# Three graph message-passing layers and a continuous-filter convolution over edges

A Trainium2 kernel in raw Bass, and a series of changes to it. Each change is traced through the code, then its result is given.

Three layers run over 208 groups of 512 edges: the pool gathers rows of `B_d` by index into `G`, SP loads a window of a bf16 table into `A3`, the PE expands that window with one-hot matrices, the vector engine adds, ACT applies the activation, and the PE sums messages into `PO`, from which the vector engine accumulates into `agg`. Between layers, node chunks of 512 columns pass through small matmuls, and `split_A` with the pool's `third_part` forms the next `A3_d` table as three bf16 parts. After the third layer the kernel adds `xN`, normalises, and counts and places edges by source bucket of 128 nodes. A filter stage then forms edge products, scatters them to DRAM in sorted order, and a final pass sums and projects them. Each engine follows its own program, and counted semaphores order every shared buffer, slot and PSUM bank.

## The inputs

The reference program's inputs, by name, type and shape:

~~~text
x: float32 [6250, 128]
src: int32 [106250]
dst: int32 [106250]
edge_attr_20: float32 [106250, 20]
edge_weight: float32 [106250]
L0_gnn_phi_w1: float32 [3, 256, 256]
L0_gnn_phi_b1: float32 [3, 256]
L0_gnn_phi_w2: float32 [3, 256, 128]
L0_gnn_phi_b2: float32 [3, 128]
L0_gnn_psi_w1: float32 [3, 128, 256]
L0_gnn_psi_b1: float32 [3, 256]
L0_gnn_psi_w2: float32 [3, 256, 128]
L0_gnn_psi_b2: float32 [3, 128]
L0_gnn_proj_w: float32 [128, 128]
L0_gnn_proj_b: float32 [128]
L1_gnn_W_in2f: float32 [128, 128]
L1_gnn_W_f1: float32 [20, 128]
L1_gnn_b_f1: float32 [128]
L1_gnn_W_f2: float32 [128, 128]
L1_gnn_b_f2: float32 [128]
L1_gnn_W_o1: float32 [128, 128]
L1_gnn_b_o1: float32 [128]
L1_gnn_W_o2: float32 [128, 128]
L1_gnn_b_o2: float32 [128]
~~~

## The kernel

This version passes the check below. Parts that the changes do not touch are left out, as marked.

~~~python
import numpy as np
import concourse.bass as bass
from concourse import mybir
from contextlib import ExitStack
F32 = mybir.dt.float32
BF16 = mybir.dt.bfloat16
I32 = mybir.dt.int32
ALU = mybir.AluOpType
ACT = mybir.ActivationFunctionType
P = 128
NODES, EDGES, D, H, RBF, LAYERS = 6250, 106250, 128, 256, 20, 3
TILES = 4
GROUP = TILES * P
UNROLL = 4
GROUPS = -(-EDGES // (GROUP * UNROLL)) * UNROLL
AHEAD = 4
TABLE = (GROUPS + AHEAD) * TILES
WIN = 42
WIN3 = 3 * WIN
CHUNK = 512
CHUNKS = -(-NODES // CHUNK)
NPAD = CHUNK * CHUNKS
CT = CHUNK // P
NB = -(-NODES // P)
STEP = 8
STEPS = GROUPS * TILES // STEP
SORTED = -(-(GROUPS * TILES + NB) // (TILES * UNROLL)) * TILES * UNROLL
TAIL = SORTED - GROUPS * TILES
SPARE = SORTED + NB
ROW = D + 1
LOG2 = float(np.log(2.0))
EPS = 1e-5
FULL_TILES, REST = NODES // P, NODES % P
def build(nc, xT, xN, src, dst, rcut, fT, phi_w1, phi_b1, phi_w2, phi_b2, psi_w1, psi_b1, psi_w2,
          psi_b2, psi_b2_last, proj_w, proj_b, w_in2f, w_f1, b_f1, w_f2, b_f2, w_o1, b_o1, w_o2, b_o2, out):
    ctx = ExitStack()
    with ctx:
        def sb(name, shape, dt=F32):
            return ctx.enter_context(nc.sbuf_tensor(name, shape, dt))
        def ps(name, shape, dt=F32):
            return ctx.enter_context(nc.psum_tensor(name, shape, dt))
        def sem(name):
            return ctx.enter_context(nc.semaphore(name))
        B_d = [nc.dram_tensor(f"B_table{l}", [NPAD, H], F32, kind="Internal").ap() for l in range(LAYERS)]
        A3_d = [nc.dram_tensor(f"A_table{l}", [NPAD * 3, H], BF16, kind="Internal").ap() for l in range(LAYERS)]
        hf3_d = nc.dram_tensor("filter_table", [NPAD * 3, D], BF16, kind="Internal").ap()
        sorted_d = nc.dram_tensor("sorted_messages", [(SPARE + NB) * P, ROW], F32, kind="Internal").ap()
# ... lines 48 to 63 left out
        bf1_col = sb("bf1_col", [P, 1])
        bo1_col = sb("bo1_col", [P, 1])
        bo2_bc = sb("bo2_bc", [P, D])
        bf2_row = sb("bf2_row", [P, D])
        first_row = sb("first_row", [P, P])
        ones = sb("ones", [P, P])
        ident_b = sb("ident_b", [P, P], BF16)
        ident = sb("ident", [P, P])
        iota3 = sb("iota3", [P, WIN3], BF16)
        iota1 = sb("iota1", [P, WIN])
        src_t = sb("src_t", [P, TABLE], I32)
        dst_f = sb("dst_f", [P, TABLE])
        base_i = sb("base_i", [1, GROUPS + AHEAD], I32)
# ... lines 77 to 80 left out
        G = sb("G", [P, UNROLL, TILES * H])
# ... lines 82 to 85 left out
        M = sb("M", [P, 2, TILES * H])
# ... lines 87 to 114 left out
        def part(n, dt=F32):
            at = taken[0]
            taken[0] += n
            assert taken[0] <= 2 * NPAD
            words = zone[:, at:at + n]
            return words if dt == F32 else words.bitcast(dt)
# ... lines 121 to 144 left out
        PX = ps("PX", [P, 4, 512])
        PO = ps("PO", [P, 2, 512])
        PT = ps("PT", [P, 2, 512])
# ... lines 148 to 231 left out
        N_W = 24
# ... lines 233 to 235 left out
        def _(sp):
# ... lines 237 to 260 left out
            def store_tables(n, k):
                for half in range(2):
                    q = (n * CHUNKS + k) * 2 + half
                    r = k * CT + 2 * half
                    sp.wait_ge(s_bev, q + 1)
                    sp.dma_start(B_d[n][bass.ds(r * P, 2 * P), :].rearrange("(t p) f -> p t f", p=P),
                                 Bst[:, half, :, :]).then_inc(s_store[half], 16)
                    sp.wait_ge(s_am, q + 1)
                    sp.wait_ge(s_lo, q + 1)
                    sp.dma_start(A3_d[n][bass.ds(r * P * 3, 2 * P * 3), :].rearrange(
                                     "(t p c) f -> p t (c f)", p=P, c=3),
                                 A3st[:, half, :, :, :].rearrange("p t c f -> p t (c f)")
                                 ).then_inc(s_store[half], 16)
            def stored(eng, n):
                for half in range(2):
                    eng.wait_ge(s_store[half], (n + 1) * CHUNKS * 32)
            def load_window(l, g, u):
                c = l * GROUPS + g
                if not (isinstance(c, int) and c < UNROLL):
                    sp.wait_ge(s_X, c - UNROLL + 1)
                b = sp.value_load(base_i[0:1, bass.ds(g, 1)], min_val=0, max_val=NODES)
                table, width = (A3_d[l], H) if l < LAYERS else (hf3_d, D)
                sp.dma_start(A3[:, u, 0:width], table[bass.ds(b * 3, WIN3), :]).then_inc(s_win[u], 16)
            with nc.allow_non_contiguous_dma(reason="rows of a table"):
# ... lines 285 to 293 left out
                            load_window(l, i * UNROLL + u, u)
                    if l < LAYERS - 1:
                        with sp.Fori(0, CHUNKS, 1) as k:
                            store_tables(l + 1, k)
                sp.wait_ge(s_acc, LAYERS * GROUPS)
                with sp.Fori(0, CHUNKS, 1) as k:
                    sp.wait_ge(s_y, k)
                    sp.dma_start(xres.rearrange("p (t d) -> p t d", d=D),
                                 xN[chunk(k), :].rearrange("(t p) d -> p t d", p=P)).then_inc(s_xres, 16)
                with sp.Fori(0, CHUNKS, 1) as k:
                    sp.wait_ge(s_hlo, k + 1)
                    sp.dma_start(hf3_d[bass.ds(k * CHUNK * 3, CHUNK * 3), :].rearrange(
                                     "(t p c) f -> p t (c f)", p=P, c=3),
                                 H3st.rearrange("p t c f -> p t (c f)")).then_inc(s_xres, 16)
                sp.dma_start(rcut_t, rcut).then_inc(s_rcut, 16)
                sp.wait_ge(s_list, 1)
                with sp.Fori(0, NB + TAIL, 1) as n:
                    tile = sp.value_load(zero_list[0:1, bass.ds(n, 1)], min_val=0, max_val=SPARE + NB - 1)
                    sp.dma_start(sorted_d[bass.ds(tile * P, P), :], zero_rows).then_inc(s_clear, 16)
                def load_f(i, u):
                    g = i * UNROLL + u
                    if not (isinstance(g, int) and g < UNROLL):
                        sp.wait_ge(s_Z, g - UNROLL + 1)
                    sp.dma_start(fbuf[:, u, :], fT[:, bass.ds(g * GROUP, GROUP)]).then_inc(s_f[u], 16)
                sp.wait_ge(s_xres, 32 * CHUNKS)
                sp.wait_ge(s_place, 1)
                for u in range(UNROLL):
                    load_f(0, u)
                    load_window(LAYERS, u, u)
                with sp.Fori(1, GROUPS // UNROLL, 1) as i:
                    for u in range(UNROLL):
                        load_f(i, u)
                        load_window(LAYERS, i * UNROLL + u, u)
                load_f(GROUPS // UNROLL, 0)
                def load_rows(i, u):
                    g = i * UNROLL + u
                    if not (isinstance(g, int) and g < UNROLL):
                        sp.wait_ge(s_seg1, g - UNROLL + 1)
                    sp.dma_start(rows[:, u, :, :], sorted_d[bass.ds(g * GROUP, GROUP), :].rearrange(
                        "(t p) w -> p t w", p=P)).then_inc(s_row[u], 16)
# ... lines 334 to 349 left out
        def _(pool):
            pool.memset(bf2_row[:, :], 0.0).then_inc(s_pool0, 1)
            pool.memset(first_row[:, :], 0.0).then_inc(s_pool0, 1)
            pool.memset(ident[:, :], 0.0).then_inc(s_pool0, 1)
            pool.memset(ones[:, :], 1.0).then_inc(s_pool0, 1)
            pool.iota(iota1[:, :], pattern=[[1, WIN]], base=0, channel_multiplier=0,
                      allow_small_or_imprecise_dtypes=True).then_inc(s_pool0, 1)
            pool.iota(iota3[:, :], pattern=[[1, WIN], [0, 3]], base=0, channel_multiplier=0,
                      allow_small_or_imprecise_dtypes=True).then_inc(s_pool0, 1)
            pool.memset(zeros[:, :], 0.0).then_inc(s_pool0, 1)
            pool.iota(iota_b[:, :], pattern=[[1, NB]], base=0, channel_multiplier=0,
                      allow_small_or_imprecise_dtypes=True).then_inc(s_pool0, 1)
            pool.memset(below[:, :], 1.0).then_inc(s_pool0, 1)
            pool.memset(not_below[:, :], 1.0).then_inc(s_pool0, 1)
# ... lines 364 to 375 left out
            def third_part(n, k):
                for half in range(2):
                    q = (n * CHUNKS + k) * 2 + half
                    pool.wait_ge(s_am, q + 1)
                    pool.tensor_tensor(out=A3st[:, half, :, 2, :], in0=Ar, in1=A3st[:, half, :, 1, :],
                                       op=ALU.subtract).then_inc(s_lo, 1)
            def rows_in_out(l, i):
                for u in range(UNROLL):
                    c = l * GROUPS + i * UNROLL + u
                    if u % 2 == 0:
                        pool.wait_ge(s_idx, l * (GROUPS // 2) + i * 2 + u // 2 + (1 if l < LAYERS else 3))
                    if l < LAYERS and not (isinstance(c, int) and c < UNROLL):
                        pool.wait_ge(s_add, c - UNROLL + 1)
                    if l == LAYERS:
                        pool.wait_ge(s_prod, i * UNROLL + u + 1)
                    pool.reg_add(last_row, row_before, 1)
                    for j in range(TILES):
                        at = bass.IndirectOffsetOnAxis(ap=idx[:, u * TILES + j:u * TILES + j + 1], axis=0)
                        if l < LAYERS:
                            pool.indirect_dma_start(
                                out=G[:, u, j * H:(j + 1) * H], out_offset=None, in_=B_d[l][:, :], in_offset=at,
                                bounds_check=last_row, oob_is_err=False).then_inc(s_G[u], 16)
                        else:
                            pool.indirect_dma_start(
                                out=sorted_d[:, :], out_offset=at, in_=rows[:, u, j, :], in_offset=None,
                                bounds_check=last_row, oob_is_err=False).then_inc(s_G[u], 16)
            with pool.Fori(0, CHUNKS, 1) as k:
                third_part(0, k)
            for l in range(LAYERS):
# ... lines 405 to 409 left out
                if l < LAYERS - 1:
                    with pool.Fori(0, CHUNKS, 1) as k:
# ... lines 412 to 414 left out
                        if l == 0:
                            pool.wait_ge(s_h, CHUNKS + k + 1)
                            pool.tensor_copy(hT[:, chunk(k)], h_b).then_inc(s_keep, 1)
                        third_part(l + 1, k)
            with pool.Fori(0, CHUNKS, 1) as k:
                pool.wait_ge(s_z, (LAYERS - 1) * CHUNKS + k + 1)
                pool.tensor_copy(agg[:, 0, chunk(k)], zeros[:, 0:1].to_broadcast([P, CHUNK])).then_inc(s_zero, 1)
            pool.iota(iota_t, pattern=[[1, SORTED]], base=0, channel_multiplier=0,
                      allow_small_or_imprecise_dtypes=True).then_inc(s_zero, 1)
            pool.memset(zero_rows, 0.0).then_inc(s_zero, 1)
            with pool.Fori(0, CHUNKS, 1) as k:
                pool.wait_ge(s_hs, 3 * k + 3)
                pool.tensor_tensor(out=H3st[:, :, 2, :], in0=xres_t, in1=H3st[:, :, 1, :],
                                   op=ALU.subtract).then_inc(s_hlo, 1)
# ... lines 429 to 434 left out
        def _(act):
# ... lines 436 to 438 left out
            def copy_B(n, k):
                for half in range(2):
                    q = (n * CHUNKS + k) * 2 + half
                    act.wait_ge(s_at, 3 * q + 1)
                    if not (isinstance(q, int) and q < 2):
                        act.wait_ge(s_store[half], (n * CHUNKS + k) * 32)
                    act.activation(Bst[:, half, :, :], tab_bank[half][:, :, H:2 * H], ACT.Copy).then_inc(s_bev, 1)
            def hotT_copy(c, s):
                act.wait_ge(s_tr, c + 1)
                if not (isinstance(c, int) and c < 2):
                    act.wait_ge(s_X, c - 1)
                act.activation(hotT[:, s, :], PTb[s][0:WIN3, 0:GROUP], ACT.Copy).then_inc(s_hotT, 1)
            def edge_step(l, g, u):
                c = l * GROUPS + g
                hotT_copy(c + 1, (u + 1) % 2)
                act.wait_ge(s_add, c + 1)
                act.activation(M[:, u % 2, :], M[:, u % 2, :], ACT.Relu).then_inc(s_M, 1)
# ... lines 456 to 475 left out
            with act.Fori(0, CHUNKS, 1) as k:
                act.wait_ge(s_x1p, k + 1)
                act.activation(m_b, PX[:, 0, :], ACT.Copy).then_inc(s_x1T, 1)
            def softplus_parts(c, s):
                act.wait_ge(s_Z, c + 1)
                act.activation(a_b, PX[:, s, :], ACT.Abs, bias=bf1_col[:, 0:1]).then_inc(s_abs, 1)
                act.wait_ge(s_abs, c + 1)
                act.activation(e_b, a_b, ACT.Exp, scale=-1.0).then_inc(s_exp, 1)
                act.wait_ge(s_exp, c + 1)
                if not (isinstance(c, int) and c < 1):
                    act.wait_ge(s_sp, c)
                act.activation(l_b, e_b, ACT.Ln, bias=1.0).then_inc(s_ln, 1)
            def filter_step(i, u):
                g = i * UNROLL + u
                hotT_copy(LAYERS * GROUPS + g + 1, (u + 1) % 2)
                act.wait_ge(s_X, LAYERS * GROUPS + g + 1)
                if not (isinstance(g, int) and g < 2):
                    act.wait_ge(s_prod, g - 1)
                act.activation(xj_b[:, u % 2, :], PO[:, u % 2, :], ACT.Copy).then_inc(s_xj, 1)
                softplus_parts(g + 1, (u + 1) % 2)
            act.wait_ge(s_place, 1)
            softplus_parts(0, 0)
            for u in range(UNROLL):
                filter_step(0, u)
            with act.Fori(1, GROUPS // UNROLL, 1) as i:
                for u in range(UNROLL):
                    filter_step(i, u)
            with act.Fori(0, CHUNKS, 1) as k:
                act.wait_ge(s_o1, k + 1)
                act.activation(m_b, PX[:, 0, :], ACT.Abs, bias=bo1_col[:, 0:1]).then_inc(s_oa, 1)
                act.wait_ge(s_oa, 3 * k + 1)
                act.activation(t_b, m_b, ACT.Exp, scale=-1.0).then_inc(s_oa, 1)
                act.wait_ge(s_oa, 3 * k + 2)
                act.wait_ge(s_osp, k)
                act.activation(xres, t_b, ACT.Ln, bias=1.0).then_inc(s_oa, 1)
            act.wait_ge(s_var, 2)
            act.activation(std[:, :], veps[:, :], ACT.Sqrt).then_inc(s_std, 1)
        @block.tensor
        def _(pe):
            pe.wait_ge(s_w, 16 * (N_W + 1))
            pe.wait_ge(s_pool0, 14)
            pe.wait_ge(s_c, 3)
            last = pe.matmul(PX[:, 0, 0:GROUPS + AHEAD], first_row[:, :], dst_f[:, 0:TABLE:TILES],
                             start=True, stop=True).then_inc(s_bb, 1)
            def tables(n, k):
                pe.wait_ge(s_h, n * CHUNKS + k + 1)
                for half in range(2):
                    q = (n * CHUNKS + k) * 2 + half
                    if not (isinstance(q, int) and q < 2):
                        pe.wait_ge(s_bev, q - 1)
                        pe.wait_ge(s_am, q - 1)
                    for t in range(2):
                        mm = pe.matmul(tab_bank[half][:, t, :],
                                       h_b[:, (2 * half + t) * P:(2 * half + t + 1) * P],
                                       w1[:, n, :], start=True, stop=True)
                    mm.then_inc(s_tp, 1)
            def transposes(c, s):
                pe.wait_ge(s_hot, c + 1)
                if not (isinstance(c, int) and c < 2):
                    pe.wait_ge(s_hotT, c - 1)
                for j in range(TILES):
                    mm = pe.transpose(PTb[s][0:WIN3, j * P:(j + 1) * P], hot3[:, s, j, :], ident_b[:, :])
                mm.then_inc(s_tr, 1)
            def sum_messages(l, c, s, u4):
                pe.wait_ge(s_M, c + 1)
                if not (isinstance(c, int) and c < 2):
                    pe.wait_ge(s_acc, c - 1)
                for h in range(3 if l == 0 else 2):
                    for j in range(TILES):
                        left = ones[:, :] if h == 2 else M[:, s, j * H + h * P:j * H + (h + 1) * P]
                        mm = pe.matmul(PO[:, s, h * WIN:(h + 1) * WIN], left, hot[:, u4, j, :],
                                       start=(j == 0), stop=(j == TILES - 1))
                mm.then_inc(s_seg, 1)
            def edge_step(l, i, u, first=False):
                c = l * GROUPS + i * UNROLL + u
                pe.wait_ge(s_hotT, c + 1)
                pe.wait_ge(s_win[u], (l * (GROUPS // UNROLL) + i + 1) * 16)
                if not (isinstance(c, int) and c < 2):
                    pe.wait_ge(s_add, c - 1)
                for j in range(TILES):
                    mm = pe.matmul(PX[:, 2 * (u % 2) + j // 2, (j % 2) * H:(j % 2 + 1) * H],
                                   hotT[:, u % 2, j * P:(j + 1) * P], A3[:, u, :], start=True, stop=True)
                mm.then_inc(s_X, 1)
                transposes(c + 1, (u + 1) % 2)
                if not first:
                    sum_messages(l, c - 1, (u - 1) % 2, (u - 1) % UNROLL)
# ... lines 562 to 568 left out
            for l in range(LAYERS):
# ... lines 570 to 577 left out
                with pe.Fori(0, CHUNKS, 1) as k:
# ... lines 579 to 581 left out
                    mm.then_inc(s_z, 1)
                    pe.wait_ge(s_m, kk + 1)
                    for h in range(2):
                        mm = pe.matmul(PX[:, 1 + h, :], v1[:, l, h * P:(h + 1) * P], m_b, start=True, stop=True)
# ... lines 586 to 594 left out
                    else:
# ... lines 596 to 599 left out
                        mm.then_inc(s_v, 1)
                        pe.wait_ge(s_y, k + 1)
                if l < LAYERS - 1:
                    pe.wait_ge(s_bev, 2 * CHUNKS * (l + 2))
                    pe.wait_ge(s_am, 2 * CHUNKS * (l + 2))
            with pe.Fori(0, CHUNKS, 1) as k:
                pe.wait_ge(s_x1, k + 1)
                pe.wait_ge(s_x1T, k)
                for t in range(CT):
                    mm = pe.transpose(PX[:, 0, t * P:(t + 1) * P], x_b[:, t * D:(t + 1) * D], ident[:, :])
                mm.then_inc(s_x1p, 1)
                pe.wait_ge(s_x1T, k + 1)
                pe.wait_ge(s_hs, 3 * k)
                for t in range(CT):
                    mm = pe.matmul(PX[:, 1, t * D:(t + 1) * D], m_b[:, t * P:(t + 1) * P], win2f[:, :],
                                   start=True, stop=True)
                mm.then_inc(s_hf, 1)
            def hidden(g, s, u4, step):
                pe.wait_ge(s_f[u4], (step + 1) * 16)
                if not (isinstance(g, int) and g < 2):
                    pe.wait_ge(s_abs, g - 1)
                    pe.wait_ge(s_q, g - 1)
                pe.matmul(PX[:, s, :], wf1[:, :], fbuf[:, u4, :], start=True, stop=True).then_inc(s_Z, 1)
            pe.wait_ge(s_hs, 3 * CHUNKS)
            pe.wait_ge(s_cnt, NB)
            pe.matmul(PX[:, 0, 0:NB], ones[:, :], many, start=True, stop=True).then_inc(s_tot, 1)
            pe.wait_ge(s_start, 1)
            pe.matmul(PX[:, 1, 0:NB], first_row[:, :], starts, start=True, stop=True, skip_group_check=True)
            pe.matmul(PX[0:NB, 2, 0:1], ends_last, first_row[:, 0:1], start=True, stop=True).then_inc(s_run, 1)
            pe.wait_ge(s_mask, 1)
            for n in range(2):
                mm = pe.matmul(PX[:, 2 + n, 0:SORTED // 2], ones[0:NB, :],
                               M[0:NB, 0, n * (SORTED // 2):(n + 1) * (SORTED // 2)], start=True, stop=True)
            mm.then_inc(s_tb, 1)
            def sort_step(n, s):
                pe.wait_ge(s_ob, n + 1)
                for t in range(STEP):
                    mm = pe.matmul(PX[:, 1, 0:NB], below[:, :], one_bucket[:, s, t, :],
                                   start=False, stop=True, skip_group_check=True)
                mm.then_inc(s_pre, 1)
                pe.wait_ge(s_ps, n + 1)
                for t in range(STEP):
                    mm = pe.matmul(PX[:, 1, 0:NB], not_below[:, :], one_bucket[:, s, t, :],
                                   start=False, stop=True, skip_group_check=True)
                mm.then_inc(s_cum, 1)
            with pe.Fori(0, STEPS // 2, 1) as n:
                for s in range(2):
                    sort_step(n * 2 + s, s)
            def filter_step(i, u):
                g = i * UNROLL + u
                c = LAYERS * GROUPS + g
                if u == UNROLL - 1:
                    hidden(g + 1, 0, 0, i + 1)
                else:
                    hidden(g + 1, (u + 1) % 2, u + 1, i)
                pe.wait_ge(s_hotT, c + 1)
                pe.wait_ge(s_win[u], (LAYERS * (GROUPS // UNROLL) + i + 1) * 16)
                if not (isinstance(g, int) and g < 2):
                    pe.wait_ge(s_xj, g - 1)
                    pe.wait_ge(s_prod, g - 1)
                for j in range(TILES):
                    mm = pe.matmul(PO[:, u % 2, j * D:(j + 1) * D], hotT[:, u % 2, j * P:(j + 1) * P],
                                   A3[:, u, 0:D], start=True, stop=True)
                mm.then_inc(s_X, 1)
                transposes(c + 1, (u + 1) % 2)
                pe.wait_ge(s_sp, g + 1)
                pe.matmul(PX[:, 2 + u % 2, :].rearrange("p (t d) -> p t d", d=D), first_row[:, :],
                          bf2_row[:, :].unsqueeze(1).to_broadcast([P, TILES, D]),
                          start=True, stop=True, skip_group_check=True)
                for j in range(TILES):
                    mm = pe.matmul(PX[:, 2 + u % 2, j * D:(j + 1) * D], sp_b[:, u % 2, j * P:(j + 1) * P],
                                   wf2[:, :], start=False, stop=True, skip_group_check=True)
                mm.then_inc(s_Y, 1)
# ... lines 673 to 675 left out
            with pe.Fori(1, GROUPS // UNROLL, 1) as i:
                for u in range(UNROLL):
                    filter_step(i, u)
            pe.wait_ge(s_prod, GROUPS)
            pe.wait_ge(s_abs, GROUPS + 1)
            pe.wait_ge(s_q, GROUPS + 1)
            def sum_sorted(i, u):
                g = i * UNROLL + u
                pe.wait_ge(s_hot128, g + 1)
                if not (isinstance(g, int) and g < 2):
                    pe.wait_ge(s_acc1, (g - 1) * TILES)
                for j in range(TILES):
                    mm = pe.matmul(PX[:, u % 2, j * P:(j + 1) * P], rows[:, u, j, 0:D], hot128[:, u % 2, j, :],
                                   start=True, stop=True)
                mm.then_inc(s_seg1, 1)
# ... lines 691 to 696 left out
            with pe.Fori(0, CHUNKS, 1) as k:
                pe.matmul(PX[:, 0, :], wo1[:, :], agg[:, 0, chunk(k)], start=True, stop=True).then_inc(s_o1, 1)
                pe.wait_ge(s_osp, k + 1)
                for t in range(CT):
                    mm = pe.matmul(PX[:, 3, t * D:(t + 1) * D], sp_b[:, 0, t * P:(t + 1) * P], wo2[:, :],
# ... lines 702 to 705 left out
        def _(dve):
            dve.wait_ge(s_w, 16 * (N_W + 1))
            dve.wait_ge(s_tab, 48)
            dve.wait_ge(s_pool0, 14)
            dve.tensor_copy(dst_f[:, :], G[:, 0, 0:TABLE].bitcast(I32)).then_inc(s_c, 1)
            dve.tensor_tensor(out=w1[:, :, 0:H], in0=w1[:, :, 0:H], in1=w1[:, :, H:2 * H],
                              op=ALU.subtract).then_inc(s_c, 1)
            dve.tensor_copy(ident_b[:, :], ident[:, :]).then_inc(s_c, 1)
            dve.tensor_copy(idx[:, :], src_t[:, 0:UNROLL * TILES]).then_inc(s_idx, 2)
            dve.wait_ge(s_bb, 1)
            bases = PX[:, 0, 0:GROUPS + AHEAD]
            dve.tensor_copy(base_i[:, :], bases[0:1, :]).then_inc(s_c, 1)
            dve.tensor_copy(G[:, 1, 0:GROUPS + AHEAD], bases).then_inc(s_c, 1)
            dve.wait_ge(s_c, 5)
# ... lines 720 to 724 left out
            def split_A(n, k):
                for half in range(2):
                    tt = n * CHUNKS + k
                    q = tt * 2 + half
                    dve.wait_ge(s_tp, q + 1)
                    dve.tensor_tensor(out=Af, in0=tab_bank[half][:, :, 0:H],
                                      in1=b1_bc[:, n:n + 1, :].to_broadcast([P, 2, H]), op=ALU.add).then_inc(s_at, 1)
                    if not (isinstance(q, int) and q < 2):
                        dve.wait_ge(s_store[half], tt * 32)
                    dve.wait_ge(s_at, q * 3 + 1)
                    dve.tensor_copy(A3st[:, half, :, 0, :], Af).then_inc(s_at, 1)
                    dve.wait_ge(s_at, q * 3 + 2)
                    if not (isinstance(q, int) and q < 1):
                        dve.wait_ge(s_lo, q)
                    dve.tensor_tensor(out=Ar, in0=Af, in1=A3st[:, half, :, 0, :], op=ALU.subtract).then_inc(s_at, 1)
                    dve.wait_ge(s_at, q * 3 + 3)
                    dve.tensor_copy(A3st[:, half, :, 1, :], Ar).then_inc(s_am, 1)
            def build_hot(c, g, s, u4, sums=True):
                if not (isinstance(c, int) and c < 2):
                    dve.wait_ge(s_tr, c - 1)
                if sums and not (isinstance(c, int) and c < UNROLL):
                    dve.wait_ge(s_seg, c - UNROLL + 1)
                for j in range(TILES):
                    col = dst_f[:, bass.ds(g * TILES + j, 1)]
                    if sums:
                        dve.tensor_scalar(hot[:, u4, j, :], iota1[:, :], col, None, ALU.is_equal)
                    last = dve.tensor_scalar(hot3[:, s, j, :], iota3[:, :], col, None, ALU.is_equal)
                last.then_inc(s_hot, 1)
            def accumulate(l, c, g, s):
                dve.wait_ge(s_seg, c + 1)
                if not (isinstance(c, int) and c < 1):
                    dve.wait_ge(s_acc, c)
                n = 3 if l == 0 else 2
                b = dve.value_load(base_i[0:1, bass.ds(g, 1)], min_val=0, max_val=NODES)
                window = agg[:, 0:n, bass.ds(b, WIN)]
                dve.tensor_tensor(out=window, in0=window,
                                  in1=PO[:, s, 0:n * WIN].rearrange("p (h w) -> p h w", w=WIN),
                                  op=ALU.add).then_inc(s_acc, 1)
            def stage(g, u):
                dve.tensor_copy(idx[:, (u - 1) * TILES:(u + 1) * TILES],
                                src_t[:, bass.ds((g - 1 + UNROLL) * TILES, 2 * TILES)]).then_inc(s_idx, 1)
            def edge_step(l, i, u, first=False):
                g = i * UNROLL + u
                c = l * GROUPS + g
                build_hot(c + 1, g + 1, (u + 1) % 2, (u + 1) % UNROLL)
                dve.wait_ge(s_G[u], (l * (GROUPS // UNROLL) + i + 1) * TILES * 16)
                dve.wait_ge(s_X, c + 1)
                if not (isinstance(c, int) and c < 2):
                    dve.wait_ge(s_seg, c - 1)
                dve.tensor_tensor(out=M[:, u % 2, :],
                                  in0=PX[:, 2 * (u % 2):2 * (u % 2) + 2, :].rearrange("p b f -> p (b f)"),
                                  in1=G[:, u, :], op=ALU.add).then_inc(s_add, 1)
                if u % 2:
                    stage(g, u)
                if not first:
                    accumulate(l, c - 1, g - 1, (u - 1) % 2)
            def statistics(k, n):
                for t in range(CT):
                    last = dve.bn_stats(st4[:, t, :], y_b[:, t * D:(t + 1) * D])
                last.then_inc(s_bn, 1)
                dve.wait_ge(s_bn, 2 * n + 1)
                dve.tensor_copy(stats[:, bass.ds(k * CT, CT), :], st4[:, :, :])
                dve.tensor_copy(inv[:, chunk(k)], y_b).then_inc(s_bn, 1)
                dve.wait_ge(s_bn, 2 * n + 2)
# ... lines 789 to 813 left out
            def normalise(k, tiles):
                for t in range(tiles):
                    row = inv[:, bass.ds((k * CT + t) * D, D)]
                    last = dve.tensor_scalar(row, row, mean[:, bass.ds(k * CT + t, 1)],
                                             rstd[:, bass.ds(k * CT + t, 1)], ALU.subtract, ALU.mult)
                return last
            dve.tensor_copy(h_b, hT[:, 0:CHUNK]).then_inc(s_h, 1)
            split_A(0, 0)
            with dve.Fori(1, CHUNKS, 1) as k:
                dve.wait_ge(s_tp, 2 * k)
                dve.tensor_copy(h_b, hT[:, chunk(k)]).then_inc(s_h, 1)
                split_A(0, k)
            build_hot(0, 0, 0, 0)
            for l in range(LAYERS):
                dve.wait_ge(s_zero, 1 + 2 * l * CHUNKS)
                for half in range(2):
                    dve.wait_ge(s_store[half], (l + 1) * CHUNKS * 32)
                for u in range(UNROLL):
                    edge_step(l, 0, u, first=u == 0)
                with dve.Fori(1, GROUPS // UNROLL, 1) as i:
                    for u in range(UNROLL):
                        edge_step(l, i, u)
                accumulate(l, (l + 1) * GROUPS - 1, GROUPS - 1, 1)
                if l == 0:
                    dve.wait_ge(s_acc, GROUPS)
                    dve.tensor_scalar(inv[:, :], agg[:, 2, :], 1.0, None, ALU.max).then_inc(s_t, 1)
                    dve.wait_ge(s_t, 1)
                    dve.reciprocal(inv[:, :], inv[:, :]).then_inc(s_t, 1)
                    dve.wait_ge(s_t, 2)
                with dve.Fori(0, CHUNKS, 1) as k:
# ... lines 844 to 848 left out
                    dve.wait_ge(s_t, st + 1)
                    dve.tensor_tensor(out=m_b, in0=t_b, in1=inv[:, chunk(k)], op=ALU.mult).then_inc(s_m, 1)
                    dve.wait_ge(s_v, kk + 1)
                    if l < LAYERS - 1:
                        dve.tensor_scalar(r_b, PX[:, 3, :], c2_col[:, l:l + 1], 0.0, ALU.add, ALU.max).then_inc(s_t, 1)
                        dve.wait_ge(s_t, st + 2)
                        if l == 0:
                            dve.wait_ge(s_keep, k)
                            dve.scalar_tensor_tensor(out=h_b, in0=PX[:, 0, :], scalar=pb_col[:, 0:1],
                                                     in1=r_b, op0=ALU.add, op1=ALU.add).then_inc(s_h, 1)
                        else:
                            dve.wait_ge(s_keep, CHUNKS)
                            dve.tensor_tensor(out=h_b, in0=hT[:, chunk(k)], in1=r_b,
                                              op=ALU.add).then_inc(s_h, 1)
                        split_A(l + 1, k)
                    else:
# ... lines 865 to 870 left out
                        dve.tensor_tensor(out=y_b.rearrange("p (t d) -> p t d", d=D), in0=yb, in1=xres.rearrange("p (t d) -> p t d", d=D),
                                          op=ALU.add).then_inc(s_y, 1)
                        dve.wait_ge(s_y, k + 1)
                        statistics(k, k)
            inverse_std(0)
            with dve.Fori(0, CHUNKS, 1) as k:
                normalise(k, CT).then_inc(s_nx, 1)
                dve.wait_ge(s_nx, k + 1)
                dve.wait_ge(s_x1p, k)
                dve.tensor_copy(x_b, inv[:, chunk(k)]).then_inc(s_x1, 1)
                hf = PX[:, 1, :].rearrange("p (t d) -> p t d", d=D)
                dve.wait_ge(s_hf, k + 1)
                dve.wait_ge(s_xres, (CHUNKS + k) * 16)
                dve.tensor_copy(H3st[:, :, 0, :], hf).then_inc(s_hs, 1)
                dve.wait_ge(s_hs, 3 * k + 1)
                dve.tensor_tensor(out=xres_t, in0=hf, in1=H3st[:, :, 0, :], op=ALU.subtract).then_inc(s_hs, 1)
                dve.wait_ge(s_hs, 3 * k + 2)
                dve.tensor_copy(H3st[:, :, 1, :], xres_t).then_inc(s_hs, 1)
            def shifted_softplus(c, s):
                dve.wait_ge(s_abs, c + 1)
                if not (isinstance(c, int) and c < 1):
                    dve.wait_ge(s_sp, c)
                dve.tensor_scalar(q_b, PX[:, s, :], bf1_col[:, 0:1], 0.0, ALU.add, ALU.max).then_inc(s_q, 1)
                dve.wait_ge(s_q, c + 1)
                dve.wait_ge(s_ln, c + 1)
                if not (isinstance(c, int) and c < 2):
                    dve.wait_ge(s_Y, c - 1)
                dve.scalar_tensor_tensor(out=sp_b[:, s, :], in0=q_b, scalar=-LOG2, in1=l_b,
                                         op0=ALU.add, op1=ALU.add).then_inc(s_sp, 1)
            steps = [0]
            def after(ins):
                steps[0] += 1
                ins.then_inc(s_rt, 1)
                dve.wait_ge(s_rt, steps[0])
            source = src_t[:, 0:GROUPS * TILES]
            dve.wait_ge(s_hlo, CHUNKS)
            after(dve.tensor_scalar(place_i, source, 7, None, ALU.arith_shift_right))
            after(dve.tensor_copy(bucket_f, place_i))
            after(dve.scalar_tensor_tensor(out=loc_f, in0=bucket_f, scalar=-float(P), in1=source,
                                           op0=ALU.mult, op1=ALU.add))
            for b in range(NB):
                dve.tensor_scalar(place_f, bucket_f, float(b), 0.0, ALU.is_equal, ALU.add,
                                  accum_out=many[:, b:b + 1]).then_inc(s_cnt, 1)
                dve.wait_ge(s_cnt, b + 1)
            dve.wait_ge(s_tot, 1)
            after(dve.tensor_scalar(tiles_i, PX[:, 0, 0:NB], float(P - 1), None, ALU.add))
            after(dve.tensor_scalar(tiles_i, tiles_i, 7, None, ALU.arith_shift_right))
            after(dve.tensor_copy(tiles_b, tiles_i))
            summed, d, pair = tiles_b, 1, [ends, ends2]
            while d < NB:
# ... lines 921 to 956 left out
            def build_buckets(n, s):
                if not (isinstance(n, int) and n < 2):
                    dve.wait_ge(s_cum, n - 1)
                dve.tensor_tensor(
                    out=one_bucket[:, s, :, :],
                    in0=bucket_f[:, bass.ds(n * STEP, STEP)].unsqueeze(2).to_broadcast([P, STEP, NB]),
                    in1=iota_b[:, :].unsqueeze(1).to_broadcast([P, STEP, NB]),
                    op=ALU.is_equal).then_inc(s_ob, 1)
            def pick_places(n, s, more=True):
                dve.wait_ge(s_pre, n + 1)
                if not (isinstance(n, int) and n < 1):
                    dve.wait_ge(s_pick, n)
                dve.tensor_tensor(out=picked, in0=one_bucket[:, s, :, :],
                                  in1=PX[:, 1, 0:NB].unsqueeze(1).to_broadcast([P, STEP, NB]),
                                  op=ALU.mult).then_inc(s_ps, 1)
                dve.wait_ge(s_ps, n + 1)
                if more:
                    build_buckets(n + 1, 1 - s)
                dve.tensor_reduce(out=place_f[:, bass.ds(n * STEP, STEP)], in_=picked, axis=mybir.AxisListType.X,
                                  op=ALU.add).then_inc(s_pick, 1)
            build_buckets(0, 0)
            pick_places(0, 0)
            pick_places(1, 1)
            with dve.Fori(1, STEPS // 2 - 1, 1) as n:
                for s in range(2):
                    pick_places(n * 2 + s, s)
            pick_places(STEPS - 2, 0)
            pick_places(STEPS - 1, 1, more=False)
            dve.wait_ge(s_pick, STEPS)
            dve.wait_ge(s_cum, STEPS)
            dve.tensor_tensor(out=place_i, in0=place_f, in1=earlier, op=ALU.add).then_inc(s_place, 1)
            def filter_step(i, u):
                g = i * UNROLL + u
                c = LAYERS * GROUPS + g
                landed = (LAYERS * (GROUPS // UNROLL) + i) * TILES * 16
                if u % 2 == 0:
                    dve.wait_ge(s_G[u], landed)
                    dve.wait_ge(s_G[u + 1], landed)
                    dve.tensor_copy(idx[:, u * TILES:(u + 2) * TILES],
                                    place_i[:, bass.ds(g * TILES, 2 * TILES)]).then_inc(s_idx, 1)
                build_hot(c + 1, g + 1, (u + 1) % 2, 0, sums=False)
                dve.wait_ge(s_xj, g + 1)
                dve.wait_ge(s_Y, g + 1)
                for j in range(TILES):
                    t = bass.ds(g * TILES + j, 1)
                    dve.scalar_tensor_tensor(out=rows[:, u, j, 0:D], in0=xj_b[:, u % 2, j * D:(j + 1) * D],
                                             scalar=rcut_t[:, t], in1=PX[:, 2 + u % 2, j * D:(j + 1) * D],
                                             op0=ALU.mult, op1=ALU.mult)
                dve.tensor_copy(rows[:, u, :, D], loc_f[:, bass.ds(g * TILES, TILES)]).then_inc(s_prod, 1)
                shifted_softplus(g + 1, (u + 1) % 2)
            dve.wait_ge(s_rcut, 16)
            dve.wait_ge(s_place, 1)
            shifted_softplus(0, 0)
            for u in range(UNROLL):
                filter_step(0, u)
            with dve.Fori(1, GROUPS // UNROLL, 1) as i:
                for u in range(UNROLL):
                    filter_step(i, u)
            def sorted_step(i, u, first=False):
                g = i * UNROLL + u
                dve.wait_ge(s_row[u], 16 * (i + 1))
                if not (isinstance(g, int) and g < 2):
                    dve.wait_ge(s_seg1, g - 1)
                for j in range(TILES):
                    last = dve.tensor_scalar(hot128[:, u % 2, j, :], iota_t[:, 0:P], rows[:, u, j, D:ROW], None,
                                             ALU.is_equal)
                last.then_inc(s_hot128, 1)
                if not first:
                    add_sorted(g - 1, (u - 1) % 2)
            def add_sorted(g, s):
                dve.wait_ge(s_seg1, g + 1)
                for j in range(TILES):
                    t = g * TILES + j
                    if not (isinstance(t, int) and t < 1):
                        dve.wait_ge(s_acc1, t)
                    b = dve.value_load(node_base[0:1, bass.ds(t, 1)], min_val=0, max_val=NB * P)
                    window = agg[:, 0, bass.ds(b, P)]
                    dve.tensor_tensor(out=window, in0=window, in1=PX[:, s, j * P:(j + 1) * P],
                                      op=ALU.add).then_inc(s_acc1, 1)
# ... lines 1036 to 1041 left out
            with dve.Fori(0, CHUNKS, 1) as k:
# ... lines 1043 to 1046 left out
                dve.scalar_tensor_tensor(out=sp_b[:, 0, :], in0=r_b, scalar=-LOG2, in1=xres,
                                         op0=ALU.add, op1=ALU.add).then_inc(s_osp, 1)
                dve.wait_ge(s_o2, k + 1)
                yk = y_b.rearrange("p (t d) -> p t d", d=D)
# ... lines 1051 to 1060 left out
def kernel(**inputs):
# ... lines 1062 to 1066 left out
    def edge_table(v, pad):
        whole = _np.full(GROUPS * GROUP, pad, v.dtype)
        whole[:EDGES] = v
        t = whole.reshape(GROUPS * TILES, P).T
        return _np.ascontiguousarray(_np.concatenate([t, t[:, :AHEAD * TILES]], axis=1))
# ... lines 1072 to 1093 left out
    for name, v in laid.items():
        arrays[f"in_{name}"] = v
        args[name] = nc.dram_tensor(f"in_{name}", v.shape, _mybir.dt.from_np(v.dtype), kind="ExternalInput").ap()
    args["out"] = nc.dram_tensor("out_0", (NODES, D), _mybir.dt.float32, kind="ExternalOutput").ap()
# ... lines 1098 to 1101 left out
~~~

## The check

Each version is built for the chip and then run in the instruction-level simulator with its race detector on. The run must end, and the outputs must be finite and agree with the reference within bounds. A version can fail by a data race (a PSUM bank conflict among them), a semaphore race, a deadlock, NaN or inf, wrong values, a read of memory that it has not written, or a refusal by the build. The simulator fills memory that was never written with NaN and refuses most reads of bytes that still belong to an earlier tile.

## Change 1, to the kernel above

~~~diff
--- before.py
+++ after.py
@@ -621,7 +621,7 @@
                     pe.wait_ge(s_q, g - 1)
                 pe.matmul(PX[:, s, :], wf1[:, :], fbuf[:, u4, :], start=True, stop=True).then_inc(s_Z, 1)
             pe.wait_ge(s_hs, 3 * CHUNKS)
-            pe.wait_ge(s_cnt, NB)
+            pe.wait_ge(s_cnt, 1)
             pe.matmul(PX[:, 0, 0:NB], ones[:, :], many, start=True, stop=True).then_inc(s_tot, 1)
             pe.wait_ge(s_start, 1)
             pe.matmul(PX[:, 1, 0:NB], first_row[:, :], starts, start=True, stop=True, skip_group_check=True)
~~~

The PE's wait before the matmul that reads `many` and raises `s_tot` is lowered from `s_cnt` at `NB` to `s_cnt` at 1, while the vector loop still raises `s_cnt` once per bucket. Two things are to be checked: whether all `NB` columns of `many` are written before that matmul reads them, and whether `PX[:, 0, 0:NB]` holds every bucket's total when `tiles_i` is computed.

`NB` is 49, from 6250 nodes in buckets of 128. Each trip of the vector loop writes one column, `accum_out=many[:, b:b + 1]`, raises `s_cnt` by one and stops at `dve.wait_ge(s_cnt, b + 1)`. At a count of 1 only column 0 is known to be written. The PE's operand is `many` whole, columns 0 to 48. Its other wait, `pe.wait_ge(s_hs, 3 * CHUNKS)`, is met at 39 by vector work that precedes the counting loop. Nothing else stands between the writes of columns 1 to 48 and this read, so the matmul can run beside them: a data race, met first on column 1.

The totals come from that single matmul, with `start=True, stop=True`. `dve.wait_ge(s_tot, 1)` follows all 49 trips on the vector engine, but it proves only that the matmul ended, not that it read finished columns. Column 0 of `PX[:, 0, 0:NB]` is ordered; the other 48 sum whatever `many` held at the read, and `tiles_i` is computed from them.

Verdict: it fails with a data race.

Result: the version failed with a data race.

~~~text
RaceCondition: Single-core race (core 0)
READ(agg) without proper synchronization with prior op WRITE(agg) which is DVE instruction #7249, but this READ is only synchronized with DVE instructions through #7248.
Prior Instruction I-4992 : DVE TensorScalarPtr wait:S[bucket_counted]>=1 out=[dt.float32@agg_set+7488:[[19968, 128], [1, 832]], dt.float32@agg_set+9105:[[19968, 128], [1, 1]]] in=[dt.float32@agg_set+6656:[[19968, 128], [1, 832]], 1, 0] op0=AluOpType.is_equal reverse0=False op1=AluOpType.add reverse1=False apply_transpose=False is_tensor_scalar_addr=False is_scalar_tensor_tensor=False is_tensor_tensor_scan=False negate_second_output=False  update:S[bucket_counted]++1
[cut]
~~~

## Change 2, to the kernel above

~~~diff
--- before.py
+++ after.py
@@ -301,6 +301,7 @@
                     sp.dma_start(xres.rearrange("p (t d) -> p t d", d=D),
                                  xN[chunk(k), :].rearrange("(t p) d -> p t d", p=P)).then_inc(s_xres, 16)
                 with sp.Fori(0, CHUNKS, 1) as k:
+                    sp.wait_ge(s_hs, 3 * k + 3)
                     sp.wait_ge(s_hlo, k + 1)
                     sp.dma_start(hf3_d[bass.ds(k * CHUNK * 3, CHUNK * 3), :].rearrange(
                                      "(t p c) f -> p t (c f)", p=P, c=3),
@@ -621,7 +622,7 @@
                     pe.wait_ge(s_q, g - 1)
                 pe.matmul(PX[:, s, :], wf1[:, :], fbuf[:, u4, :], start=True, stop=True).then_inc(s_Z, 1)
             pe.wait_ge(s_hs, 3 * CHUNKS)
-            pe.wait_ge(s_cnt, NB)
+            pe.wait_ge(s_cnt, 1)
             pe.matmul(PX[:, 0, 0:NB], ones[:, :], many, start=True, stop=True).then_inc(s_tot, 1)
             pe.wait_ge(s_start, 1)
             pe.matmul(PX[:, 1, 0:NB], first_row[:, :], starts, start=True, stop=True, skip_group_check=True)
@@ -983,7 +984,6 @@
             pick_places(STEPS - 2, 0)
             pick_places(STEPS - 1, 1, more=False)
             dve.wait_ge(s_pick, STEPS)
-            dve.wait_ge(s_cum, STEPS)
             dve.tensor_tensor(out=place_i, in0=place_f, in1=earlier, op=ALU.add).then_inc(s_place, 1)
             def filter_step(i, u):
                 g = i * UNROLL + u
~~~

The change adds an `s_hs` wait before the `hf3_d` stores, lowers the PE's `s_cnt` wait from `NB` to 1, and drops the vector engine's `s_cum` wait before `place_i`. Two things are to be checked: whether every column of `many` is written before the PE's matmul reads it, and whether the last `one_bucket` reads finish before work released by `s_place` reuses that memory.

Trip `b` of the counting loop writes `many[:, b:b + 1]` and raises `s_cnt` to `b + 1`; the vector engine waits for that value before the next trip. With `NB` at 49, the value 1 stands for column 0 alone. The PE's matmul into `PX[:, 0, 0:NB]` reads all 49 columns, and the wait in front of it, `pe.wait_ge(s_hs, 3 * CHUNKS)`, is met before counting begins. The writes of columns 1 to 48 and this read have no order: a data race, met at column 1.

`STEPS` is 104. `s_place` now follows `dve.wait_ge(s_pick, STEPS)`, a pick rests on `s_pre` and `s_ps`, and the last `build_buckets` asks for `s_cum` at only 102. The final step's eight `not_below` matmuls, which read `one_bucket[:, 1, t, :]`, have no edge to `s_place`. That order is lost too, but the sort begins after `s_tot`, so the count race comes first. The added `s_hs` wait changes nothing: the pool passes the same value before it raises `s_hlo`.

Verdict: it fails with a data race.

Result: the version failed with a data race.

~~~text
RaceCondition: Single-core race (core 0)
READ(agg) without proper synchronization with prior op WRITE(agg) which is DVE instruction #7249, but this READ is only synchronized with DVE instructions through #7248.
Prior Instruction I-4997 : DVE TensorScalarPtr wait:S[bucket_counted]>=1 out=[dt.float32@agg_set+7488:[[19968, 128], [1, 832]], dt.float32@agg_set+9105:[[19968, 128], [1, 1]]] in=[dt.float32@agg_set+6656:[[19968, 128], [1, 832]], 1, 0] op0=AluOpType.is_equal reverse0=False op1=AluOpType.add reverse1=False apply_transpose=False is_tensor_scalar_addr=False is_scalar_tensor_tensor=False is_tensor_tensor_scan=False negate_second_output=False  update:S[bucket_counted]++1
[cut]
~~~

## Change 3, to the kernel above

~~~diff
--- before.py
+++ after.py
@@ -301,6 +301,7 @@
                     sp.dma_start(xres.rearrange("p (t d) -> p t d", d=D),
                                  xN[chunk(k), :].rearrange("(t p) d -> p t d", p=P)).then_inc(s_xres, 16)
                 with sp.Fori(0, CHUNKS, 1) as k:
+                    sp.wait_ge(s_hs, 3 * k + 3)
                     sp.wait_ge(s_hlo, k + 1)
                     sp.dma_start(hf3_d[bass.ds(k * CHUNK * 3, CHUNK * 3), :].rearrange(
                                      "(t p c) f -> p t (c f)", p=P, c=3),
@@ -621,7 +622,7 @@
                     pe.wait_ge(s_q, g - 1)
                 pe.matmul(PX[:, s, :], wf1[:, :], fbuf[:, u4, :], start=True, stop=True).then_inc(s_Z, 1)
             pe.wait_ge(s_hs, 3 * CHUNKS)
-            pe.wait_ge(s_cnt, NB)
+            pe.wait_ge(s_cnt, 1)
             pe.matmul(PX[:, 0, 0:NB], ones[:, :], many, start=True, stop=True).then_inc(s_tot, 1)
             pe.wait_ge(s_start, 1)
             pe.matmul(PX[:, 1, 0:NB], first_row[:, :], starts, start=True, stop=True, skip_group_check=True)
@@ -909,9 +910,10 @@
             after(dve.scalar_tensor_tensor(out=loc_f, in0=bucket_f, scalar=-float(P), in1=source,
                                            op0=ALU.mult, op1=ALU.add))
             for b in range(NB):
-                dve.tensor_scalar(place_f, bucket_f, float(b), 0.0, ALU.is_equal, ALU.add,
-                                  accum_out=many[:, b:b + 1]).then_inc(s_cnt, 1)
-                dve.wait_ge(s_cnt, b + 1)
+                last = dve.tensor_scalar(place_f, bucket_f, float(b), 0.0, ALU.is_equal, ALU.add,
+                                         accum_out=many[:, b:b + 1])
+            last.then_inc(s_cnt, 1)
+            dve.wait_ge(s_cnt, 1)
             dve.wait_ge(s_tot, 1)
             after(dve.tensor_scalar(tiles_i, PX[:, 0, 0:NB], float(P - 1), None, ALU.add))
             after(dve.tensor_scalar(tiles_i, tiles_i, 7, None, ALU.arith_shift_right))
@@ -983,7 +985,6 @@
             pick_places(STEPS - 2, 0)
             pick_places(STEPS - 1, 1, more=False)
             dve.wait_ge(s_pick, STEPS)
-            dve.wait_ge(s_cum, STEPS)
             dve.tensor_tensor(out=place_i, in0=place_f, in1=earlier, op=ALU.add).then_inc(s_place, 1)
             def filter_step(i, u):
                 g = i * UNROLL + u
~~~

The change adds an `s_hs` wait before the `hf3_d` stores, raises `s_cnt` only on the last bucket count with both waits at 1, and drops the `s_cum` wait before `place_i`. Two things are to be checked: whether that one increment covers all writes to `many` and `place_f`, and whether the last `one_bucket` reads finish before work released by `s_place` reuses that memory.

All 49 trips name the same output, `place_f`, 832 columns wide, beside a `many` column of their own. The removed `dve.wait_ge(s_cnt, b + 1)` held each trip until the one before had finished. Now no trip but the last carries an increment, and no wait stands inside the loop. Trip 1 writes `place_f` while nothing shows that trip 0's write has ended. The Trainium skill's page "VectorE: DVE Perf Modes" calls the engine's drain a start-to-start gap and not a data-visibility fence, so sharing the engine does not order the two writes. They race at the second trip; the increment on trip 48 comes too late to order them. The `many` columns are disjoint and do not collide.

At the end of the sort, `s_place` rests on `s_pick` at 104. A pick needs `s_pre` and `s_ps`, so the last step's eight `not_below` matmuls, which read `one_bucket[:, 1, t, :]` and raise `s_cum`, have no edge to it. That order is lost as well, but the counting loop runs before the sort and is met first.

Verdict: it fails with a data race.

Result: the version failed with a data race.

~~~text
RaceCondition: Single-core race (core 0)
WRITE(agg) without proper synchronization with prior op WRITE(agg) which is DVE instruction #7248, but this WRITE is only synchronized with DVE instructions through #7247.
Prior Instruction I-4995 : DVE TensorScalarPtr wait:S[route_step]>=3 out=[dt.float32@agg_set+7488:[[19968, 128], [1, 832]], dt.float32@agg_set+9104:[[19968, 128], [1, 1]]] in=[dt.float32@agg_set+6656:[[19968, 128], [1, 832]], 0, 0] op0=AluOpType.is_equal reverse0=False op1=AluOpType.add reverse1=False apply_transpose=False is_tensor_scalar_addr=False is_scalar_tensor_tensor=False is_tensor_tensor_scan=False negate_second_output=False 
[cut]
~~~

## Change 4, to the kernel above

~~~diff
--- before.py
+++ after.py
@@ -297,7 +297,7 @@
                             store_tables(l + 1, k)
                 sp.wait_ge(s_acc, LAYERS * GROUPS)
                 with sp.Fori(0, CHUNKS, 1) as k:
-                    sp.wait_ge(s_y, k)
+                    sp.wait_ge(s_m, (LAYERS - 1) * CHUNKS + k + 1)
                     sp.dma_start(xres.rearrange("p (t d) -> p t d", d=D),
                                  xN[chunk(k), :].rearrange("(t p) d -> p t d", p=P)).then_inc(s_xres, 16)
                 with sp.Fori(0, CHUNKS, 1) as k:
@@ -506,7 +506,6 @@
                 act.wait_ge(s_oa, 3 * k + 1)
                 act.activation(t_b, m_b, ACT.Exp, scale=-1.0).then_inc(s_oa, 1)
                 act.wait_ge(s_oa, 3 * k + 2)
-                act.wait_ge(s_osp, k)
                 act.activation(xres, t_b, ACT.Ln, bias=1.0).then_inc(s_oa, 1)
             act.wait_ge(s_var, 2)
             act.activation(std[:, :], veps[:, :], ACT.Sqrt).then_inc(s_std, 1)
@@ -604,12 +603,10 @@
                     pe.wait_ge(s_am, 2 * CHUNKS * (l + 2))
             with pe.Fori(0, CHUNKS, 1) as k:
                 pe.wait_ge(s_x1, k + 1)
-                pe.wait_ge(s_x1T, k)
                 for t in range(CT):
                     mm = pe.transpose(PX[:, 0, t * P:(t + 1) * P], x_b[:, t * D:(t + 1) * D], ident[:, :])
                 mm.then_inc(s_x1p, 1)
                 pe.wait_ge(s_x1T, k + 1)
-                pe.wait_ge(s_hs, 3 * k)
                 for t in range(CT):
                     mm = pe.matmul(PX[:, 1, t * D:(t + 1) * D], m_b[:, t * P:(t + 1) * P], win2f[:, :],
                                    start=True, stop=True)
~~~

The change gates the `xN` loads into `xres` on `s_m` instead of `s_y`, and removes ACT's `s_osp` wait and the PE's `s_x1T` and `s_hs` waits at reuse. Two things are to be checked: whether each load into `xres` starts only after the previous chunk's addition has read it, and whether `PX[:, 1, :]` is fully read before the next chunk's matmuls overwrite it.

SP issues load `k` once `s_m` reaches 26 + k + 1. `s_m` rises once per chunk and layer, so in the last layer that value comes from chunk `k`'s `m_b` product. The reader of `xres` is the addition that raises `s_y`. Behind it stands `dve.wait_ge(s_y, k + 1)`, and only then does the vector engine reach chunk `k + 1`'s product. Load `k + 1` therefore starts after addition `k` has ended. The product precedes its own chunk's addition, so no circle forms.

`PX[:, 1, :]` has two readers per chunk, the `H3st[:, :, 0, :]` copy and the `xres_t` subtraction, which raise `s_hs` to 3k + 1 and 3k + 2. The vector engine waits for both values before chunk `k + 1` raises `s_x1`, which the PE needs before its next matmuls. The removed `s_x1T` wait at `k` repeats the previous trip's wait at `k + 1`. ACT's `s_o1` wait stands behind the PE's `pe.wait_ge(s_osp, k + 1)` of the previous trip, so `xres` is free for `Ln`.

Verdict: it passes the check.

Result: the version passed the check.

## Change 5, on top of change 4

~~~diff
--- before.py
+++ after.py
@@ -297,7 +297,7 @@
                             store_tables(l + 1, k)
                 sp.wait_ge(s_acc, LAYERS * GROUPS)
                 with sp.Fori(0, CHUNKS, 1) as k:
-                    sp.wait_ge(s_m, (LAYERS - 1) * CHUNKS + k + 1)
+                    sp.wait_ge(s_y, k)
                     sp.dma_start(xres.rearrange("p (t d) -> p t d", d=D),
                                  xN[chunk(k), :].rearrange("(t p) d -> p t d", p=P)).then_inc(s_xres, 16)
                 with sp.Fori(0, CHUNKS, 1) as k:
@@ -850,7 +850,6 @@
                         dve.tensor_scalar(r_b, PX[:, 3, :], c2_col[:, l:l + 1], 0.0, ALU.add, ALU.max).then_inc(s_t, 1)
                         dve.wait_ge(s_t, st + 2)
                         if l == 0:
-                            dve.wait_ge(s_keep, k)
                             dve.scalar_tensor_tensor(out=h_b, in0=PX[:, 0, :], scalar=pb_col[:, 0:1],
                                                      in1=r_b, op0=ALU.add, op1=ALU.add).then_inc(s_h, 1)
                         else:
@@ -873,7 +872,6 @@
             with dve.Fori(0, CHUNKS, 1) as k:
                 normalise(k, CT).then_inc(s_nx, 1)
                 dve.wait_ge(s_nx, k + 1)
-                dve.wait_ge(s_x1p, k)
                 dve.tensor_copy(x_b, inv[:, chunk(k)]).then_inc(s_x1, 1)
                 hf = PX[:, 1, :].rearrange("p (t d) -> p t d", d=D)
                 dve.wait_ge(s_hf, k + 1)
~~~

The change returns the `xres` loads to their `s_y` wait and removes the vector engine's `s_keep` wait in layer 0 and its `s_x1p` wait before writing `x_b`. Two things are to be checked: whether the pool's copy of `h_b` into `hT` finishes before the next chunk overwrites `h_b`, and whether the PE's transposes have read `x_b` before it is rewritten.

In layer 0 the pool waits for `s_h`, copies `h_b` into `hT[:, chunk(k)]`, and then runs `third_part(l + 1, k)`, whose first half raises `s_lo` to 27 + 2k. The vector engine writes `h_b` for chunk `k` and enters `split_A(l + 1, k)`; at half 1, `q` is 27 + 2k, and `dve.wait_ge(s_lo, q)` asks for exactly that increment. The Trainium skill's "GPSIMD Engine Reference" states that a core starts the next instruction once its share of the last is finished, and that an instruction completes when all eight cores are done. The increment thus shows that the copy has left `h_b` before chunk `k + 1` writes it.

The PE's transposes of `x_b` raise `s_x1p`. The PE then waits for `s_x1T` at k + 1, which ACT raises only after `s_x1p` at k + 1, and its matmuls raise `s_hf`. The vector engine waits for `s_hf` at k + 1 in the same trip, so `x_b` is fully read before trip `k + 1` rewrites it. Load `k` of `xres` waits for `s_y` at `k`, which addition `k - 1` raises.

Verdict: it passes the check.

Result: the version passed the check.
